# Key rotary embedding: half swap moved from DMA to the Scalar engine, with the products and final combine reworked

A Trainium2 kernel in raw Bass, reviewed for correctness before it was run.

## The reference

~~~python
import numpy as np
import jax
import jax.numpy as jnp
def _softmax(x, axis=-1):
    return jax.nn.softmax(x, axis=axis)
def _gelu(x):
    return jax.nn.gelu(x, approximate=True)
def _silu(x):
    return jax.nn.silu(x)
def _sigmoid(x):
    return jax.nn.sigmoid(x)
def _layernorm(x, axis=-1, eps=1e-05):
    m = jnp.mean(x, axis=axis, keepdims=True)
    v = jnp.var(x, axis=axis, keepdims=True)
    return (x - m) / jnp.sqrt(v + eps)
def _scatter_add(tgt, idx, src, axis=0):
    return tgt.at[idx].add(src)
def _segment_sum(src, seg, n):
    return jax.ops.segment_sum(src, seg, n)
kernel_name = 'mk_xattn_ffn_d1_seqx_r8_18c863'
def setup_inputs(seed: int=0):
    np.random.seed(seed)
    _w = jnp.asarray
    def _rec_inputs():
        import jax
        import jax.numpy as jnp
        _rk = jax.random.key(seed)
        x = 7.22e-05 + 1 * jax.random.normal(jax.random.fold_in(_rk, 1), (8, 128, 512), jnp.float32)
        _lenS = 128 - jax.random.randint(jax.random.fold_in(_rk, 7), (8,), 0, max(1, 128 // 4) + 1, jnp.int32)
        _lenS2 = 128 - jax.random.randint(jax.random.fold_in(_rk, 8), (8,), 0, max(1, 128 // 4) + 1, jnp.int32)
        _ctx_4096P = jax.random.normal(jax.random.fold_in(_rk, 11), (8, 16, 512), jnp.float32)
        _ctx_4096c = jax.random.dirichlet(jax.random.fold_in(_rk, 511), 0.3 * jnp.ones((16,), jnp.float32), (8, 128))
        _ctx_4096t = jnp.einsum('bsk,bkd->bsd', _ctx_4096c, _ctx_4096P)
        _ctx_4096t = _ctx_4096t * jax.lax.rsqrt(jnp.mean(jnp.square(_ctx_4096t)) + 1e-12) * 0.953939
        ctx_4096 = 4.13588e-05 + 0.999923 * (_ctx_4096t + 0.3 * jax.random.normal(jax.random.fold_in(_rk, 611), (8, 128, 512), jnp.float32))
        _validS = jnp.arange(128)[None, :] < _lenS[:, None]
        _validS2 = jnp.arange(128)[None, :] < _lenS2[:, None]
        _causal = jnp.tril(jnp.ones((128, 128), dtype=bool))
        mask_1x1xSxS2_bk0 = jnp.logical_not(jnp.broadcast_to(_validS2[0:1, None, None, :], (1, 1, 128, 128)))
        return (x, ctx_4096, mask_1x1xSxS2_bk0)
    x, ctx_4096, mask_1x1xSxS2_bk0 = _rec_inputs()
    def _L0_xattn_setup():
        import jax, jax.numpy as jnp
        import numpy as np
        B, T, D_MODEL = (1, 256, 512)
        NUM_Q_HEADS, NUM_KV_HEADS, KEY_SIZE = (32, 8, 128)
        ATTN_MULT = 0.08838834764831845
        MAX_ATTN_VAL = 30.0
        def rotate_half(x):
            x1, x2 = jnp.split(x, 2, axis=-1)
            return jnp.concatenate((-x2, x1), axis=-1)
        def apply_rope(x):
            b, t, h, d = x.shape
            exponents = jnp.arange(0, d, 2, dtype=jnp.float32)
            inv_freq = 1.0 / 10000.0 ** (exponents / d)
            pos = jnp.arange(t, dtype=jnp.float32)
            phase = pos[:, None] * inv_freq[None, :]
            phase = jnp.tile(phase, (1, 2))[None, :, None, :]
            return (x * jnp.cos(phase) + rotate_half(x) * jnp.sin(phase)).astype(x.dtype)
        key = jax.random.key(seed)
        ks = jax.random.split(key, 8)
        query = jax.random.normal(ks[0], (B, T, D_MODEL), dtype=jnp.float32)
        kk = jax.random.normal(ks[1], (B, T, D_MODEL), dtype=jnp.float32)
        vv = jax.random.normal(ks[2], (B, T, D_MODEL), dtype=jnp.float32)
        mask = jnp.tril(jnp.ones((T, T), dtype=bool))[None, None, :, :]
        s = 0.02
        Wq = jax.random.normal(ks[3], (D_MODEL, NUM_Q_HEADS * KEY_SIZE), dtype=jnp.float32) * s
        Wk = jax.random.normal(ks[4], (D_MODEL, NUM_KV_HEADS * KEY_SIZE), dtype=jnp.float32) * s
        Wv = jax.random.normal(ks[5], (D_MODEL, NUM_KV_HEADS * KEY_SIZE), dtype=jnp.float32) * s
        Wo = jax.random.normal(ks[6], (NUM_Q_HEADS * KEY_SIZE, D_MODEL), dtype=jnp.float32) * s
        return {'query': query, 'key': kk, 'value': vv, 'mask': mask, 'Wq': Wq, 'Wk': Wk, 'Wv': Wv, 'Wo': Wo}
    _L0_xattn_all = _L0_xattn_setup()
    _L0_xattn_in = {k: v for k, v in _L0_xattn_all.items() if k in ('Wq', 'Wk', 'Wv', 'Wo')}
    del _L0_xattn_all
    def _L0_ffn_setup():
        import jax, jax.numpy as jnp
        import numpy as np
        NF4_CODE = jnp.array([-1.0, -0.6961928009986877, -0.5250730514526367, -0.39491748809814453, -0.28444138169288635, -0.18477343022823334, -0.09105003625154495, 0.0, 0.07958029955625534, 0.16093020141124725, 0.24611230194568634, 0.33791524171829224, 0.44070982933044434, 0.5626170039176941, 0.7229568362236023, 1.0], dtype=jnp.float32)
        BLOCKSIZE = 64
        def nf4_quant_dequant(w):
            shape = w.shape
            flat = w.reshape(-1, BLOCKSIZE)
            absmax = jnp.max(jnp.abs(flat), axis=1, keepdims=True)
            normalized = flat / jnp.where(absmax == 0, 1.0, absmax)
            bounds = (NF4_CODE[:-1] + NF4_CODE[1:]) * 0.5
            idx = jnp.searchsorted(bounds, normalized)
            return (NF4_CODE[idx] * absmax).reshape(shape)
        key = jax.random.key(seed)
        k1, k2, k3, kx = jax.random.split(key, 4)
        D, H = (512, 1376)
        scale = 0.02
        w1 = jax.random.normal(k1, (H, D), jnp.float32) * scale
        w2 = jax.random.normal(k2, (H, D), jnp.float32) * scale
        w3 = jax.random.normal(k3, (D, H), jnp.float32) * scale
        x = jax.random.normal(kx, (2, 256, D), jnp.float32)
        return {'x': x, 'w1': w1, 'w2': w2, 'w3': w3}
    _L0_ffn_all = _L0_ffn_setup()
    _L0_ffn_in = {k: v for k, v in _L0_ffn_all.items() if k in ('w1', 'w2', 'w3')}
    del _L0_ffn_all
    return {'x': x, 'ctx_4096': ctx_4096, 'mask_1x1xSxS2_bk0': mask_1x1xSxS2_bk0, 'L0_xattn_Wq': _L0_xattn_in['Wq'], 'L0_xattn_Wk': _L0_xattn_in['Wk'], 'L0_xattn_Wv': _L0_xattn_in['Wv'], 'L0_xattn_Wo': _L0_xattn_in['Wo'], 'L0_ffn_w1': _L0_ffn_in['w1'], 'L0_ffn_w2': _L0_ffn_in['w2'], 'L0_ffn_w3': _L0_ffn_in['w3']}
def reference(x, ctx_4096, mask_1x1xSxS2_bk0, L0_xattn_Wq, L0_xattn_Wk, L0_xattn_Wv, L0_xattn_Wo, L0_ffn_w1, L0_ffn_w2, L0_ffn_w3):
    import jax
    import jax.numpy as jnp
    def _L0_xattn_ref(query, key, value, mask, Wq, Wk, Wv, Wo):
        import jax, jax.numpy as jnp
        import numpy as np
        B, T, D_MODEL = (1, 256, 512)
        NUM_Q_HEADS, NUM_KV_HEADS, KEY_SIZE = (32, 8, 128)
        ATTN_MULT = 0.08838834764831845
        MAX_ATTN_VAL = 30.0
        def rotate_half(x):
            x1, x2 = jnp.split(x, 2, axis=-1)
            return jnp.concatenate((-x2, x1), axis=-1)
        def apply_rope(x):
            b, t, h, d = x.shape
            exponents = jnp.arange(0, d, 2, dtype=jnp.float32)
            inv_freq = 1.0 / 10000.0 ** (exponents / d)
            pos = jnp.arange(t, dtype=jnp.float32)
            phase = pos[:, None] * inv_freq[None, :]
            phase = jnp.tile(phase, (1, 2))[None, :, None, :]
            return (x * jnp.cos(phase) + rotate_half(x) * jnp.sin(phase)).astype(x.dtype)
        b, t, _ = query.shape
        d = KEY_SIZE
        h, kv_h = (NUM_Q_HEADS, NUM_KV_HEADS)
        g = h // kv_h
        q = (query @ Wq).reshape(b, t, h, d)
        k = (key @ Wk).reshape(b, t, kv_h, d)
        v = (value @ Wv).reshape(b, t, kv_h, d)
        q = apply_rope(q)
        k = apply_rope(k)
        q = q.reshape(b, t, kv_h, g, d)
        logits = jnp.einsum('btkgd,bTkd->bkgtT', q, k).astype(jnp.float32)
        logits = logits * ATTN_MULT
        logits = MAX_ATTN_VAL * jnp.tanh(logits / MAX_ATTN_VAL)
        m = mask[:, :, None, :, :]
        logits = jnp.where(m, logits, -1e+30)
        weights = jax.nn.softmax(logits, axis=-1).astype(query.dtype)
        attn = jnp.einsum('bkgtT,bTkd->btkgd', weights, v)
        attn = attn.reshape(b, t, h * d)
        return attn @ Wo
    def _L0_ffn_ref(x, w1, w2, w3):
        import jax, jax.numpy as jnp
        import numpy as np
        NF4_CODE = jnp.array([-1.0, -0.6961928009986877, -0.5250730514526367, -0.39491748809814453, -0.28444138169288635, -0.18477343022823334, -0.09105003625154495, 0.0, 0.07958029955625534, 0.16093020141124725, 0.24611230194568634, 0.33791524171829224, 0.44070982933044434, 0.5626170039176941, 0.7229568362236023, 1.0], dtype=jnp.float32)
        BLOCKSIZE = 64
        def nf4_quant_dequant(w):
            shape = w.shape
            flat = w.reshape(-1, BLOCKSIZE)
            absmax = jnp.max(jnp.abs(flat), axis=1, keepdims=True)
            normalized = flat / jnp.where(absmax == 0, 1.0, absmax)
            bounds = (NF4_CODE[:-1] + NF4_CODE[1:]) * 0.5
            idx = jnp.searchsorted(bounds, normalized)
            return (NF4_CODE[idx] * absmax).reshape(shape)
        dq1 = nf4_quant_dequant(w1)
        dq2 = nf4_quant_dequant(w2)
        dq3 = nf4_quant_dequant(w3)
        gate = jnp.einsum('bsd,hd->bsh', x, dq1)
        up = jnp.einsum('bsd,hd->bsh', x, dq2)
        h = jax.nn.silu(gate) * up
        return jnp.einsum('bsh,dh->bsd', h, dq3)
    x = x + _L0_xattn_ref(_layernorm(x, axis=-1), ctx_4096, ctx_4096, mask_1x1xSxS2_bk0, L0_xattn_Wq, L0_xattn_Wk, L0_xattn_Wv, L0_xattn_Wo)
    x = x + _L0_ffn_ref(_layernorm(x, axis=-1), L0_ffn_w1, L0_ffn_w2, L0_ffn_w3)
    return x
_drawn_inputs = setup_inputs
def setup_inputs(seed=0):
    import zlib
    import numpy as np
    out = dict(_drawn_inputs(seed))
    spreads = {}
    factors = {}
    for name, (base, spread) in spreads.items():
        noise = np.random.default_rng([zlib.crc32(name.encode()), seed]).standard_normal(out[name].shape)
        drawn = base * np.exp(spread * noise) if base else spread * noise
        out[name] = jnp.asarray(drawn.astype(out[name].dtype))
    for name, factor in factors.items():
        out[name] = (out[name] * factor).astype(out[name].dtype)
    return out
~~~

## The kernel before

This version passed the check below.

Parts that the change does not touch are left out, as marked.

~~~python
import numpy as np
import concourse.bass as bass
import concourse.mybir as mybir
B, S, D = 8, 128, 512
TOK = B * S
KT = D // 128
NKV, G, DH = 8, 4, 128
NQ = NKV * G
HID = 1376
HT = -(-HID // 128)
HLAST = HID - 128 * (HT - 1)
BLK = 64
W3_RUNS = [[(0, 5), (21, 27)], [(5, 11), (27, 32)], [(11, 16), (32, 38)], [(16, 21), (38, 43)]]
NFW = 11 * D
CH = 22 * BLK
MULT, CAP = 0.08838834764831845, 30.0
EPS = 1e-5
NF4_CODE = [-1.0, -0.6961928009986877, -0.5250730514526367, -0.39491748809814453, -0.28444138169288635,
            -0.18477343022823334, -0.09105003625154495, 0.0, 0.07958029955625534, 0.16093020141124725,
            0.24611230194568634, 0.33791524171829224, 0.44070982933044434, 0.5626170039176941,
            0.7229568362236023, 1.0]
def nf4_constants():
# ... lines 23 to 33 left out
def build(nc, x_d, ctx_t, wk_d, wv_d, wq_d, wo_d, nf_d, mask_t, table_d, out_d):
    from contextlib import ExitStack
    f32, f32r, u8 = mybir.dt.float32, mybir.dt.float32r, mybir.dt.uint8
    ALU, ACT, AX = mybir.AluOpType, mybir.ActivationFunctionType, mybir.AxisListType
    BOUNDS, STEPS = nf4_constants()
    ctx = ExitStack()
    with ctx:
        def sem(name):
            return ctx.enter_context(nc.semaphore(name))
        def sb(name, shape, dt=f32, where=ctx):
            return where.enter_context(nc.sbuf_tensor(name, shape, dt))
# ... lines 45 to 85 left out
        vcur = sb("vcur", [128, B, DH + 1])
        sw = sb("sw", [128, 2, 512])
        eb = sb("eb", [128, 2, 512])
        qT = sb("qT", [128, 2, G, 512])
        with ExitStack() as ffn:
            nfw = sb("nfw", [128, CH], f32, ffn)
        wqh = sb("wqh", [128, G, KT, 128], f32r)
        wql = sb("wql", [128, G, KT, 128], f32r)
# ... lines 94 to 103 left out
        with ExitStack() as loop:
            nfq = sb("nfq", [128, 5, CH], u8, loop)
        vst = sb("vst", [128, 4, 512])
        with ExitStack() as context:
            cth = sb("cth", [128, KT, TOK], f32r, context)
            ctl = sb("ctl", [128, KT, TOK], f32r, context)
        with ExitStack() as loop:
            cs_loop = sb("cs_loop", [128, 2, 2, 512], f32, loop)
            nfx = sb("nfx", [128, CH], f32, loop)
        sb("ffn_place", [128, 6144])
        with ExitStack() as ffn:
            nfy = sb("nfy", [128, CH], f32, ffn)
        woh1 = sb("woh1", [128, G, D], f32r)
        with ExitStack() as start:
# ... lines 118 to 120 left out
        ks_d = nc.dram_tensor("ks_scratch", (NKV, 2, 128, 512), f32, kind="Internal").ap()
        vs_d = nc.dram_tensor("vs_scratch", (NKV, 2, 128, B // 2, DH), f32, kind="Internal").ap()
        dq12 = nc.dram_tensor("dq12_scratch", (128, 2 * NFW), f32, kind="Internal").ap()
        dq3 = nc.dram_tensor("dq3_scratch", (128, NFW), f32, kind="Internal").ap()
        bank = [ctx.enter_context(nc.psum_tensor(f"bank{i}", [128, 512], f32)) for i in range(5)]
        avp = ctx.enter_context(nc.psum_tensor("avp", [128, 2, 512], f32))
        trp = ctx.enter_context(nc.psum_tensor("trp", [128, 512], f32))
        prj, prj2, lgp = [bank[0], bank[1]], [bank[2], bank[3]], bank[4]
        trg = [trp, lgp]
        tab_in, mask_in, x_in = sem("tab_in"), sem("mask_in"), sem("x_in")
        piece_in = [sem(f"piece_in{i}") for i in range(4)]
        early_in = [sem(f"early_in{i}") for i in range(8)]
        piece_hi, piece_lo, piece_lo_dve = sem("piece_hi"), sem("piece_lo"), sem("piece_lo_dve")
        k_out = [sem(f"k_out{i}") for i in range(8)]
        v_out = [sem(f"v_out{i}") for i in range(4)]
        k_in = [sem("k_in0"), sem("k_in1")]
        v_in = [sem("v_in0"), sem("v_in1")]
        nf_in, nf_max, nf_norm, nf_above = sem("nf_in"), sem("nf_max"), sem("nf_norm"), sem("nf_above")
        nf_acc, nf_scaled, nf_out = sem("nf_acc"), sem("nf_scaled"), sem("nf_out")
        consts, masks, mask_count = sem("consts"), sem("masks"), sem("mask_count")
        ln_var, ln_guess, ln_step = sem("ln_var"), sem("ln_guess"), sem("ln_step")
        xn_done, xt_done, xt_hi, xt_lo = sem("xn_done"), sem("xt_done"), sem("xt_hi"), sem("xt_lo")
        proj_done, cs_done, roped = sem("proj_done"), sem("cs_done"), sem("roped")
        swapped = [sem("swapped0"), sem("swapped1")]
        vproj_done, v_copied = sem("vproj_done"), sem("v_copied")
        logits_done, tanh_done, exp_done, weights_done = (sem("logits_done"), sem("tanh_done"), sem("exp_done"),
                                                          sem("weights_done"))
        av_done, recip_done, an_done = sem("av_done"), sem("recip_done"), sem("an_done")
        at_done, at_hi, at_lo = sem("at_done"), sem("at_hi"), sem("at_lo")
        out_done, y_done = sem("out_done"), sem("y_done")
        wt_done, wt_hi, wt_lo = sem("wt_done"), sem("wt_hi"), sem("wt_lo")
        gate_done, silu_done, h_done, h_hi, h_lo = (sem("gate_done"), sem("silu_done"), sem("h_done"), sem("h_hi"),
                                                    sem("h_lo"))
        mask_step = sem("mask_step")
        down_done, final_done, stored = sem("down_done"), sem("final_done"), sem("stored")
        block = ctx.enter_context(nc.Block())
        def wait(eng, what, value):
            if not isinstance(value, int) or value > 0:
                eng.wait_ge(what, value)
        NSTEP = NKV * B
        NUNIT = NKV * 2 * G
        AHEAD = 6
        def unit_parts(u):
            return u // 8, u % 8 // 4, u % 4
        NK = 16
        WQ0, WO0 = 24, 28
        FIRST_POOL = (0, 3, 6, 8, 10, 16, 18, 20, 22, 24, 26)
        NF_BUF = [nfa, nfv, nfx]
        def nf_bufs(c):
            if c == 0:
                return nfv, nfa
            if c > NKV:
                return [(nfw, nfa), (nfv, nfy), (nfa, nfv)][c - NKV - 1]
            return NF_BUF[(2 * c - 4) % 3], NF_BUF[(2 * c - 3) % 3]
        def nf_stored(c):
            return 32 + 16 * c if c <= NKV else 32 * (c - NKV) + 32 + 16 * NKV
        def products(ru, slot):
            return (cs_start if ru < NK + AHEAD else cs_loop)[:, slot, :, :]
        def split(eng, n):
            if n <= WO0:
# ... lines 181 to 200 left out
        STAGED = 20
        UNITS = [(0, 0), (1, 0), (0, 1), (1, 1)] + [(t, half) for t in range(2, HT) for half in range(2)]
# ... lines 203 to 226 left out
        def wt_bank(n):
            return prj[n % 2] if n < 2 else trg[n % 2]
        def xt_bank(b):
            return prj[b % 2][:, :] if b < 4 else avp[:, b % 2, :]
        @block.sync
        def _(sp):
# ... lines 233 to 235 left out
            def first_piece(n):
# ... lines 237 to 242 left out
                else:
                    src = wk_d[max(0, n - 4)]
                dst, arrived, _ = source(n)
                sp.dma_start(dst, src).then_inc(arrived, 16)
            def nf_load(c):
                if c == 1:
                    sp.wait_ge(nf_above, 15)
                else:
                    sp.wait_ge(nf_out, nf_stored(c - 2))
                sp.dma_start(nf_bufs(c)[0][:, :], nf_d[:, c * CH:(c + 1) * CH]).then_inc(nf_in, 16)
            def nf_store(c):
                sp.wait_ge(nf_scaled, c + 1)
                acc = nf_bufs(c)[1]
                if 1 <= c <= NKV:
                    sp.dma_start(dq12[:, (c - 1) * CH:c * CH], acc[:, :]).then_inc(nf_out, 16)
                    return
                at = 0
                for lo, hi in W3_RUNS[max(0, c - NKV)]:
                    sp.dma_start(dq3[:, 0:4 * HID].rearrange("p (a e) -> p a e", a=2)[:, :, lo * BLK:hi * BLK],
                                 acc[:, :].rearrange("p (a e) -> p a e", a=2)[:, :, at * BLK:(at + hi - lo) * BLK])\
                        .then_inc(nf_out, 16)
                    at += hi - lo
            def swap(ru, slot):
                sp.wait_ge(cs_done, ru + 1)
                wait(sp, roped, ru - 1)
                part = products(ru, slot)
                sp.dma_start(sw[0:64, slot, :], part[64:128, 1, :]).then_inc(swapped[slot], 16)
                sp.dma_start(sw[64:128, slot, :], part[0:64, 1, :]).then_inc(swapped[slot], 16)
            def query_swap(u):
                if u < NUNIT:
                    swap(NK + u, u % 2)
            def k_store(u):
                wait(sp, roped, u + 1)
                sp.dma_start(ks_d[u % 8, u // 8], qT[:, u % 8 // 4, u % 4, :]).then_inc(k_out[u % 8], 16)
            for n in range(5):
                first_piece(n)
            sp.dma_start(tab[:, :, :], table_d).then_inc(tab_in, 16)
            sp.dma_start(mt8[:, :], mask_t).then_inc(mask_in, 16)
            for n in range(5, 16):
                first_piece(n)
            for u in range(NK):
                swap(u, u % 2)
                if u > 0:
                    k_store(u - 1)
                for n in {6: (16, 17), 7: (18, 19), 14: (20,), 15: (21, 22)}.get(u, ()):
                    first_piece(n)
            k_store(NK - 1)
            for n in range(23, 28):
                first_piece(n)
            for v in range(16):
                if v == 14:
                    nf_load(1)
                if v == 5:
                    for n in range(28, 32):
                        piece(n, wo_d[n - WO0], n % 4)
                if v == 8:
                    for i in range(8):
                        wait(sp, k_out[i], 32)
                    for i in range(4):
                        wait(sp, v_out[i], 16)
                    wait(sp, consts, 2)
                    sp.dma_start(kcur[:, 0, :], ks_d[0, 0]).then_inc(k_in[0], 16)
                    sp.dma_start(vcur[:, 0:4, 0:DH], vs_d[0, 0]).then_inc(v_in[0], 16)
# ... lines 306 to 320 left out
            def head(kv):
                last = kv == NKV - 1
                for b in range(B):
# ... lines 324 to 342 left out
                    if last and b == 2:
                        sp.wait_ge(proj_done, NK + NUNIT)
                        nf_load(NKV + 1)
                    if last and b == 3:
# ... lines 347 to 386 left out
        def _(pe):
# ... lines 388 to 398 left out
            def q_unit(u):
                kv, half, g = unit_parts(u)
                if half == 0:
                    split(pe, WQ0 + g + 1 if kv == 0 else 8 * kv + 25 + g)
                wait(pe, cs_done, NK + u - 1)
                o, cs = prj[u % 2][:, :], slice(half * 512, (half + 1) * 512)
                for k in range(KT):
                    nc.tensor.matmul(o, wqh[:, g, k, :], xh[:, k, cs], start=k == 0, stop=False)
                    nc.tensor.matmul(o, wqh[:, g, k, :], xl[:, k, cs], start=False, stop=False)
                    last = nc.tensor.matmul(o, wql[:, g, k, :], xh[:, k, cs], start=False, stop=k == KT - 1)
                last.then_inc(proj_done, 1)
            def out_unit(j):
                kv, b = j // B, j % B
# ... lines 412 to 430 left out
            for u in range(NK):
                half, kv = u // 8, u % 8
                if u > 0:
                    split(pe, 5 + u if half == 0 else 16)
                wait(pe, cs_done, u - 1)
                cs = slice(half * 512, (half + 1) * 512)
                wh, wl, o = wch[kv // 4][:, kv % 4, :], wcl[kv // 4][:, kv % 4, :], prj[u % 2][:, :]
                for k in range(KT):
# ... lines 439 to 443 left out
                    last = nc.tensor.matmul(o, wl[:, ks], cth[:, k, cs], start=False, stop=k == KT - 1)
                last.then_inc(proj_done, 1)
                if u == 7:
                    pe.wait_ge(masks, 1)
# ... lines 448 to 452 left out
            def logits(j):
                kv, h, s = j // B, j % B // 4, j % 4
                if s == 0:
                    pe.wait_ge(roped, NK + 8 * kv + 4 * h + 4)
                    pe.wait_ge(k_in[h], 16 * kv + 16)
                wait(pe, tanh_done, j)
                nc.tensor.matmul(lgp[:, :], kcur[:, h, s * 128:(s + 1) * 128],
                                 qT[:, h, :, s * 128:(s + 1) * 128], start=True, stop=True).then_inc(logits_done, 1)
            for v in range(16):
                c, b = v // B, v % B
# ... lines 463 to 506 left out
            def weight_transposes(n):
                pe.wait_ge(piece_in[n % 4], 16 * (STAGED + n // 4 + 1))
                if n < 2:
                    pe.wait_ge(cs_done, NK + NUNIT)
                elif n == 2:
                    pe.wait_ge(at_lo, NKV * B)
# ... lines 513 to 517 left out
            def token_transposes(b):
# ... lines 519 to 523 left out
                if b in (2, 3, 6, 7):
                    pe.wait_ge(xt_lo, B + b - 1)
                transpose4(xt_bank(b), lambda k: sw[:, b % 2, k * 128:(k + 1) * 128]).then_inc(xt_done, 1)
            logits(1)
            for kv in range(NKV):
# ... lines 529 to 568 left out
            def down(b, n, o):
# ... lines 570 to 573 left out
                return nc.tensor.matmul(o, al, w3h[0:p, n, :], start=False, stop=n == HT - 1)
            outs = [prj[0], prj[1], prj2[0], prj2[1]]
            w3_transposes(0)
            w3_transposes(1)
# ... lines 578 to 592 left out
        def _(act):
            def nf_above_bound(c, i):
                if i == 0:
                    act.wait_ge(nf_norm, c + 1)
                n = 15 * c + i
                if n == 15:
                    for k in range(4):
                        act.wait_ge(v_out[k], 64)
                wait(act, nf_acc, n - 4 if 0 < c < 11 else n - 1)
                nc.scalar.activation(nf_mask(c, i), nf_bufs(c)[0][:, :], ACT.Sign, bias=bnd[:, i:i + 1])\
                    .then_inc(nf_above, 1)
            def high(n):
                slot = n % 4
                act.wait_ge(piece_in[slot], 16 * (n // 4 - 1))
                if n < 36:
                    hi = woh0[:, slot, :] if n < 32 else flat(wqh[:, slot, :, :])
                    act.wait_ge(*((vproj_done, 8) if n < 32 else (proj_done, NK + 5 + slot)))
                else:
                    kv = (n - 32) // 8
                    if n % 8 < 4:
                        hi = flat(wqh[:, slot, :, :])
                        act.wait_ge(proj_done, NK + 8 * kv + 5 + slot)
                    else:
                        hi = woh[(kv + 1) % 2][:, slot, :]
                        act.wait_ge(*((out_done, 8 * kv) if kv > 0 else (vproj_done, 16)))
                nc.scalar.activation(hi, stage[:, slot, :], ACT.Copy).then_inc(piece_hi, 1)
            def flat(ap):
                return ap.rearrange("p k n -> p (k n)")
            def first_hi(n):
                src, arrived, value = source(n)
                if 16 <= n < WQ0:
                    act.wait_ge(proj_done, 12 if n < 20 else 16)
                act.wait_ge(arrived, value)
                nc.scalar.activation(parts(n)[0], src, ACT.Copy).then_inc(piece_hi, 1)
            def first_token_hi(i):
                act.wait_ge(xt_done, i + 1)
                nc.scalar.activation(xh[:, :, i * 128:(i + 1) * 128],
                                     trp[:, :].rearrange("p (k t) -> p k t", k=KT), ACT.Copy).then_inc(xt_hi, 1)
            for n in range(16):
                first_hi(n)
                if n == 9:
                    act.dma_start(y[:, :, :], x_d.rearrange("b s d -> s b d")).then_inc(x_in, 16)
            act.dma_start(nfv[:, :], nf_d[:, 0:CH]).then_inc(nf_in, 16)
            for u in range(10, NK):
                first_token_hi(u - 10)
                if u >= 12:
                    first_hi(u + 4)
            act.wait_ge(consts, 3)
            for v in range(16):
                act.wait_ge(vproj_done, v + 1)
                wait(act, v_out[v % 4], 16 * (v // 4))
                nc.scalar.activation(vst[:, v % 4, :], prj2[v % 2][:, :], ACT.Copy).then_inc(v_copied, 1)
                if v < 2:
                    first_token_hi(6 + v)
                for n in range(20 + 2 * v, 22 + 2 * v) if v < 4 else ():
                    first_hi(n)
                for i in nf_values(v + 1):
                    nf_above_bound(0, i)
                if 9 <= v < 13:
                    high(28 + v - 9)
            def weights(j):
                act.wait_ge(logits_done, j + 1)
                wait(act, av_done, j - 1)
                nc.scalar.activation(eb[:, j % 2, :], lgp[:, :], ACT.Tanh, scale=MULT / CAP).then_inc(tanh_done, 1)
                act.wait_ge(tanh_done, j + 1)
                nc.scalar.activation(eb[:, j % 2, :], eb[:, j % 2, :], ACT.Exp, scale=CAP).then_inc(exp_done, 1)
            def head(kv):
                last = kv == NKV - 1
                for b in range(B):
# ... lines 662 to 667 left out
                    if j + 2 < NSTEP:
                        weights(j + 2)
                    act.wait_ge(at_done, j + 1)
                    wait(act, out_done, j - 3)
                    nc.scalar.activation(ath[:, j % 4, :], trp[:, :], ACT.Copy).then_inc(at_hi, 1)
                    for c, i in signs[1:]:
                        nf_above_bound(c, i)
# ... lines 675 to 682 left out
            def weight_hi(n):
                act.wait_ge(wt_done, n + 1)
                if n >= 4:
                    act.wait_ge(gate_done, units_of(n // 2 - 2))
                nc.scalar.activation(wgh[:, n // 2 % 2, n % 2, :, :],
                                     wt_bank(n)[:, :].rearrange("p (k h) -> p k h", k=KT), ACT.Copy).then_inc(wt_hi, 1)
            def token_hi(b):
                act.wait_ge(xt_done, B + b + 1)
                nc.scalar.activation(xh[:, :, b * 128:(b + 1) * 128],
                                     xt_bank(b).rearrange("p (k t) -> p k t", k=KT), ACT.Copy).then_inc(xt_hi, 1)
            def silu(n):
                act.wait_ge(gate_done, n + 1)
                wait(act, h_done, n - 1)
                nc.scalar.activation(sg[:, n % 2, :], prj[n % 2][:, :], ACT.Silu).then_inc(silu_done, 1)
            def hidden_hi(n):
                t, half = UNITS[n]
                act.wait_ge(h_done, n + 1)
                nc.scalar.activation(hh[:, t, half * 512:(half + 1) * 512], hf[:, n % 2, :], ACT.Copy).then_inc(h_hi, 1)
            weights(0)
            weights(1)
# ... lines 703 to 725 left out
            for n in range(HT):
                m = 2 * HT + n
                p = 128 if n < HT - 1 else HLAST
                act.wait_ge(wt_done, m + 1)
                if n == 0:
                    act.wait_ge(gate_done, 2 * HT)
                if 1 <= n < 3:
                    for c, i in nf_signs(NSTEP + 2 * HT + n - 1):
                        nf_above_bound(c, i)
                nc.scalar.activation(w3h[0:p, n, :].rearrange("h (a r q) -> h a q r", a=2, q=2),
                                     trg[m % 2][0:p, :].rearrange("h (a q r) -> h a q r", a=2, q=2), ACT.Copy)\
                    .then_inc(wt_hi, 1)
        @block.vector
        def _(dve):
# ... lines 740 to 743 left out
            def spread(ap):
                return ap.rearrange("p (b o) -> p b o", o=1).to_broadcast([128, CH // BLK, BLK])
            def nf_prepare(c):
                dve.wait_ge(nf_in, 16 * c + 16)
                wait(dve, nf_scaled, c - 1)
                wait(dve, nf_norm, c)
# ... lines 750 to 756 left out
            def nf_add(c, i):
                n, acc = 15 * c + i, nf_bufs(c)[1]
                dve.wait_ge(nf_above, n + 1)
                if i == 0:
                    if c == 1:
                        dve.wait_ge(vproj_done, 16)
                    if c == NKV + 2:
                        dve.wait_ge(out_done, NSTEP)
                    op = nc.vector.tensor_scalar(acc[:, :], nf_mask(c, i), STEPS[0], NF4_CODE[0], ALU.mult, ALU.add)
                else:
                    dve.wait_ge(nf_acc, n)
                    op = nc.vector.scalar_tensor_tensor(acc[:, :], nf_mask(c, i), STEPS[i], acc[:, :],
                                                        ALU.mult, ALU.add)
                op.then_inc(nf_acc, 1)
            def rope_parts(ru, slot, both):
                dve.wait_ge(proj_done, ru + 1)
                wait(dve, roped, ru - 1)
                nc.vector.tensor_tensor(
                    products(ru, slot).rearrange("p c (b t) -> p c b t", b=4),
                    prj[slot][:, :].rearrange("p (o b t) -> p o b t", o=1, b=4).to_broadcast([128, 2, 4, S]),
                    both.rearrange("p c (o t) -> p c o t", o=1).to_broadcast([128, 2, 4, S]), ALU.mult)\
                    .then_inc(cs_done, 1)
            nc.vector.memset(ones[:, :], 1.0).then_inc(consts, 1)
            nc.vector.memset(vcur[:, :, :], 1.0).then_inc(consts, 1)
            for i in range(15):
                last = nc.vector.memset(bnd[:, i:i + 1], -BOUNDS[i])
            last.then_inc(consts, 1)
            nc.vector.memset(half_neg[:, :], -0.5).then_inc(consts, 1)
            def first_low(n):
                dve.wait_ge(piece_hi, n + 1)
                hi, lo = parts(n)
                nc.vector.tensor_tensor(lo, source(n)[0], as_f32(hi), ALU.subtract).then_inc(piece_lo_dve, 1)
            for n in (1, 2, 4):
                first_low(n)
            dve.wait_ge(mask_in, 16)
            nc.vector.tensor_copy(maskf[:, :], mt8[:, :]).then_inc(masks, 1)
            def mask_tables():
                dve.wait_ge(mask_count, 1)
                nc.vector.tensor_scalar(nomask[:, :], trp[:, 0:S], 0.5, None, ALU.is_lt).then_inc(mask_step, 1)
                nc.vector.tensor_scalar(keep[:, :], trp[:, 0:S], 0.5, None, ALU.is_gt).then_inc(mask_step, 1)
                dve.wait_ge(mask_step, 2)
                nc.vector.tensor_tensor(maskf[:, :], maskf[:, :], nomask[:, :], ALU.add)
                nc.vector.tensor_tensor(csq[:, 0, :], tab[:, 0, :], keep[:, :], ALU.mult)
                nc.vector.tensor_tensor(csq[:, 1, :], tab[:, 1, :], keep[:, :], ALU.mult).then_inc(masks, 1)
            def ln_moments(k, tokens, ahead=0):
                for b in tokens[ahead:]:
# ... lines 803 to 811 left out
            def ln_rstd(k, tokens):
                bs = slice(tokens[0], tokens[-1] + 1)
                dve.wait_ge(ln_guess, k + 1)
                nc.vector.tensor_tensor(corr[:, bs], guess[:, bs], guess[:, bs], ALU.mult).then_inc(ln_step, 1)
                dve.wait_ge(ln_step, 6 * k + 3)
                nc.vector.tensor_tensor(corr[:, bs], corr[:, bs], veps[:, bs], ALU.mult).then_inc(ln_step, 1)
                dve.wait_ge(ln_step, 6 * k + 4)
                nc.vector.tensor_scalar(corr[:, bs], corr[:, bs], -0.5, 1.5, ALU.mult, ALU.add).then_inc(ln_step, 1)
                dve.wait_ge(ln_step, 6 * k + 5)
                nc.vector.tensor_tensor(rstd[:, bs], guess[:, bs], corr[:, bs], ALU.mult).then_inc(ln_step, 1)
                dve.wait_ge(ln_step, 6 * k + 6)
            def ln_stats(k, tokens):
                ln_moments(k, tokens)
                ln_rstd(k, tokens)
            def normalise(b, to):
                nc.vector.tensor_scalar(to[:, b % 2, :], y[:, b, :], mv[:, b, 0:1], rstd[:, b:b + 1],
                                        ALU.subtract, ALU.mult).then_inc(xn_done, 1)
            def token_lo(b, round, src):
                dve.wait_ge(xt_hi, 8 * round + b + 1)
                ts = slice(b * 128, (b + 1) * 128)
                nc.vector.tensor_tensor(xl[:, :, ts], src.rearrange("p (k t) -> p k t", k=KT),
                                        as_f32(xh[:, :, ts]), ALU.subtract).then_inc(xt_lo, 1)
            def token(i):
                token_lo(i, 0, trp[:, :])
                if i + 2 < B:
                    dve.wait_ge(xt_done, i + 1)
                    normalise(i + 2, nrm)
            dve.wait_ge(tab_in, 16)
            for u in range(NK):
                rope_parts(u, u % 2, tab[:, 0:2, :])
                for n in {0: (5,), 1: (7,), 2: (9, 12), 3: (11, 13), 4: (14,), 5: (15,)}.get(u, ()):
                    first_low(n)
                if u == 5:
                    dve.wait_ge(x_in, 16)
                    for b in range(4):
                        nc.vector.bn_stats(stat[:, b, :], y[:, b, :])
                if u == 6:
                    ln_moments(0, range(B), 4)
                if u == 7:
                    ln_rstd(0, range(B))
                    normalise(0, nrm)
                    normalise(1, nrm)
                if u == 8:
                    mask_tables()
                if u >= 10:
                    token(u - 10)
                if u in (13, 14):
                    first_low(2 * u - 9)
            nf_prepare(0)
            for v in range(16):
                if v < 2:
                    token(6 + v)
                if 1 <= v < 5:
                    first_low(19 + 2 * v)
# ... lines 866 to 868 left out
                if u is not None:
                    rope_parts(NK + u, u % 2, csq[:, :, :])
            def add_out(unit):
                dve.wait_ge(out_done, unit + 1)
                nc.vector.tensor_tensor(y[:, unit % 8, :], prj2[unit % 2][:, :], y[:, unit % 8, :], ALU.add)\
                    .then_inc(y_done, 1)
            def head(kv):
                last = kv == NKV - 1
                for b in range(B):
# ... lines 878 to 884 left out
                    nc.vector.tensor_tensor(
                        nrm[:, b % 2, :].rearrange("p (a c d) -> p a c d", a=2, c=2),
                        avp[:, :, 0:2 * (DH + 1)].rearrange("p a (c d) -> p a c d", c=2)[:, :, :, 0:DH],
                        rs[:, :].rearrange("p (a c o) -> p a c o", a=2, c=2).to_broadcast([128, 2, 2, DH]),
                        ALU.mult).then_inc(an_done, 1)
                    adds = nf_adds(j)
                    before = max(1, len(adds) - 1)
# ... lines 892 to 896 left out
                    if u < NUNIT:
                        rope_parts(NK + u, u % 2, csq[:, :, :])
                    for c, i in adds[before:]:
                        nf_add(c, i)
# ... lines 901 to 903 left out
                    nc.vector.tensor_tensor(atl[:, j % 4, :], trp[:, :], as_f32(ath[:, j % 4, :]),
                                            ALU.subtract).then_inc(at_lo, 1)
                    if last and b == 4:
                        dve.wait_ge(y_done, NSTEP - 5)
                        dve.wait_ge(roped, NK + NUNIT)
                        ln_stats(1, range(0, 2))
                        normalise(0, sw)
                        normalise(1, sw)
                    if last and b == 5:
# ... lines 913 to 924 left out
            def weight_lo(n):
                dve.wait_ge(wt_hi, n + 1)
                nc.vector.tensor_tensor(wgl[:, n // 2 % 2, n % 2, :, :],
                                        wt_bank(n)[:, :].rearrange("p (k h) -> p k h", k=KT),
                                        as_f32(wgh[:, n // 2 % 2, n % 2, :, :]), ALU.subtract).then_inc(wt_lo, 1)
            for kv in range(NKV):
                head(kv)
            add_out(NSTEP - 2)
            dve.wait_ge(y_done, NSTEP - 1)
            ln_stats(3, range(4, 6))
            normalise(4, sw)
            normalise(5, sw)
            weight_lo(2)
            weight_lo(3)
# ... lines 939 to 941 left out
            for b in range(4, 6):
                token_lo(b, 1, xt_bank(b))
                normalise(b + 2, sw)
            def hidden(n):
                dve.wait_ge(silu_done, n + 1)
                wait(dve, h_lo, n - 1)
                nc.vector.tensor_tensor(hf[:, n % 2, :], prj2[n % 2][:, :], sg[:, n % 2, :], ALU.mult)\
                    .then_inc(h_done, 1)
            for n in range(len(UNITS)):
# ... lines 951 to 965 left out
            for n in range(HT):
# ... lines 967 to 970 left out
                    dve.wait_ge(h_lo, 2 * HT)
                if 1 <= n < 3:
                    for c, i in nf_adds(NSTEP + 2 * HT + n - 1):
                        nf_add(c, i)
                nc.vector.tensor_tensor(w3l[0:p, n, :].rearrange("h (a r q) -> h a q r", a=2, q=2),
                                        trg[m % 2][0:p, :].rearrange("h (a q r) -> h a q r", a=2, q=2),
                                        as_f32(w3h[0:p, n, :]).rearrange("h (a r q) -> h a q r", a=2, q=2),
                                        ALU.subtract).then_inc(wt_lo, 1)
            outs = [prj[0], prj[1], prj2[0], prj2[1]]
            for b in range(B):
                dve.wait_ge(down_done, b + 1)
                nc.vector.tensor_tensor(y[:, b, :], outs[b % 4][:, :], y[:, b, :], ALU.add).then_inc(final_done, 1)
        @block.gpsimd
        def _(pool):
            def low(slot, hi, lo, n):
                pool.wait_ge(piece_hi, n + 1)
                nc.gpsimd.tensor_tensor(lo, stage[:, slot, :], hi.bitcast(f32), ALU.subtract).then_inc(piece_lo, 1)
            def flat(ap):
                return ap.rearrange("p k n -> p (k n)")
            def rope(ru, slot, dst):
                pool.wait_ge(cs_done, ru + 1)
                pool.wait_ge(swapped[slot], 32 * (ru // 2 + 1))
                nc.gpsimd.tensor_tensor(dst, products(ru, slot)[:, 0, :], sw[:, slot, :], ALU.add).then_inc(roped, 1)
            def first_low(n):
                pool.wait_ge(piece_hi, n + 1)
                hi, lo = parts(n)
                nc.gpsimd.tensor_tensor(lo, source(n)[0], hi.bitcast(f32), ALU.subtract).then_inc(piece_lo, 1)
            def power(k, tokens):
                pool.wait_ge(ln_var, k + 1)
                bs = slice(tokens[0], tokens[-1] + 1)
                nc.gpsimd.tensor_tensor(guess[:, bs], veps[:, bs], half_neg[:, bs], ALU.pow).then_inc(ln_guess, 1)
            def nf_blocks(buf, by):
                blocks = buf[:, :].rearrange("p (b e) -> p b e", e=BLK)
                return nc.gpsimd.tensor_tensor(blocks, blocks, by.rearrange("p (b o) -> p b o", o=1)
                                               .to_broadcast([128, CH // BLK, BLK]), ALU.mult)
            def nf_normalise(c):
                pool.wait_ge(nf_max, 3 * c + 3)
                nf_blocks(nf_bufs(c)[0], nfr[:, :]).then_inc(nf_norm, 1)
            def nf_rescale(c):
                pool.wait_ge(nf_acc, 15 * c + 15)
                nf_blocks(nf_bufs(c)[1], nfm[:, c % 2, :]).then_inc(nf_scaled, 1)
            for n in (0, 3, 6):
                first_low(n)
            for u in range(NK):
                if u >= 8:
                    pool.wait_ge(k_out[u - 8], 16)
                rope(u, u % 2, qT[:, u % 8 // 4, u % 4, :])
                for n in {0: (8,), 2: (10,), 12: (16,), 13: (18,)}.get(u, ()):
                    first_low(n)
                if u == 5:
                    power(0, range(B))
            first_low(20)
            nf_normalise(0)
            for n in (22, 24, 26):
                first_low(n)
            pool.wait_ge(masks, 2)
            def query_rope(u):
                kv, half, g = unit_parts(u)
                if u < 8:
                    pool.wait_ge(k_out[u], 32)
                else:
                    pool.wait_ge(logits_done, 8 * (kv - 1) + 4 * half + 4)
                rope(NK + u, u % 2, qT[:, half, g, :])
            def mask(j):
                pool.wait_ge(exp_done, j + 1)
                part = eb[:, j % 2, :].rearrange("p (g t) -> p g t", g=G)
                nc.gpsimd.tensor_tensor(part, part,
                                        maskf[:, :].rearrange("p (o t) -> p o t", o=1).to_broadcast([128, G, S]),
                                        ALU.mult).then_inc(weights_done, 1)
            for u in range(AHEAD):
                if u == 5:
# ... lines 1042 to 1074 left out
            for n, (t, half) in enumerate(UNITS):
                cs = slice(half * 512, (half + 1) * 512)
                pool.wait_ge(h_hi, n + 1)
                nc.gpsimd.tensor_tensor(hl[:, t, cs], hf[:, n % 2, :], hh[:, t, cs].bitcast(f32), ALU.subtract)\
                    .then_inc(h_lo, 1)
                for c in nf_prepares(NSTEP + n):
# ... lines 1081 to 1084 left out
def kernel(x, ctx_4096, mask_1x1xSxS2_bk0, L0_xattn_Wq, L0_xattn_Wk, L0_xattn_Wv, L0_xattn_Wo,
# ... lines 1086 to 1104 left out
    phase = np.tile(np.arange(S, dtype=np.float32)[None, :] * inv[:, None], (2, 1)).astype(np.float32)
# ... lines 1106 to 1110 left out
    args = [nc.dram_tensor(name, a.shape, mybir.dt.from_np(a.dtype), kind="ExternalInput").ap()
            for name, a in arrays.items()]
    out = nc.dram_tensor("out", (B, S, D), mybir.dt.float32, kind="ExternalOutput").ap()
# ... lines 1114 to 1117 left out
~~~

## The change

The key path no longer sends its sine product through two SBUF-to-SBUF DMAs per unit to exchange the halves. The Scalar engine copies the projection out of PSUM with its halves exchanged while the Vector engine forms the cosine product. The Vector engine then multiplies the swapped copy by the sine table, and GpSimd subtracts the two products. This takes DMA latency out of the 16 key units and lets splitting work fill the gap between the two products.

~~~diff
--- before.py
+++ after.py
@@ -150,9 +150,9 @@
         out_done, y_done = sem("out_done"), sem("y_done")
         wt_done, wt_hi, wt_lo = sem("wt_done"), sem("wt_hi"), sem("wt_lo")
         gate_done, silu_done, h_done, h_hi, h_lo = (sem("gate_done"), sem("silu_done"), sem("h_done"), sem("h_hi"),
                                                     sem("h_lo"))
-        mask_step = sem("mask_step")
+        mask_step, key_swapped = sem("mask_step"), sem("key_swapped")
         down_done, final_done, stored = sem("down_done"), sem("final_done"), sem("stored")
         block = ctx.enter_context(nc.Block())
         def wait(eng, what, value):
             if not isinstance(value, int) or value > 0:
@@ -280,9 +280,8 @@
             sp.dma_start(mt8[:, :], mask_t).then_inc(mask_in, 16)
             for n in range(5, 16):
                 first_piece(n)
             for u in range(NK):
-                swap(u, u % 2)
                 if u > 0:
                     k_store(u - 1)
                 for n in {6: (16, 17), 7: (18, 19), 14: (20,), 15: (21, 22)}.get(u, ()):
                     first_piece(n)
@@ -627,15 +626,26 @@
             def first_token_hi(i):
                 act.wait_ge(xt_done, i + 1)
                 nc.scalar.activation(xh[:, :, i * 128:(i + 1) * 128],
                                      trp[:, :].rearrange("p (k t) -> p k t", k=KT), ACT.Copy).then_inc(xt_hi, 1)
-            for n in range(16):
+            def key_swap(u):
+                act.wait_ge(proj_done, u + 1)
+                wait(act, cs_done, u - 1)
+                nc.scalar.activation(sw[0:64, u % 2, :], prj[u % 2][64:128, :], ACT.Copy)
+                nc.scalar.activation(sw[64:128, u % 2, :], prj[u % 2][0:64, :], ACT.Copy).then_inc(key_swapped, 1)
+            for n in range(12):
                 first_hi(n)
                 if n == 9:
                     act.dma_start(y[:, :, :], x_d.rearrange("b s d -> s b d")).then_inc(x_in, 16)
-            act.dma_start(nfv[:, :], nf_d[:, 0:CH]).then_inc(nf_in, 16)
-            for u in range(10, NK):
-                first_token_hi(u - 10)
+            for u in range(NK):
+                key_swap(u)
+                if u < 2:
+                    first_hi(2 * u + 12)
+                    first_hi(2 * u + 13)
+                if u == 1:
+                    act.dma_start(nfv[:, :], nf_d[:, 0:CH]).then_inc(nf_in, 16)
+                if u >= 10:
+                    first_token_hi(u - 10)
                 if u >= 12:
                     first_hi(u + 4)
             act.wait_ge(consts, 3)
             for v in range(16):
@@ -775,8 +785,21 @@
                     products(ru, slot).rearrange("p c (b t) -> p c b t", b=4),
                     prj[slot][:, :].rearrange("p (o b t) -> p o b t", o=1, b=4).to_broadcast([128, 2, 4, S]),
                     both.rearrange("p c (o t) -> p c o t", o=1).to_broadcast([128, 2, 4, S]), ALU.mult)\
                     .then_inc(cs_done, 1)
+            def key_cos(u):
+                dve.wait_ge(proj_done, u + 1)
+                wait(dve, roped, u - 1)
+                nc.vector.tensor_tensor(products(u, u % 2)[:, 0, :].rearrange("p (b t) -> p b t", b=4),
+                                        prj[u % 2][:, :].rearrange("p (b t) -> p b t", b=4),
+                                        tab[:, 0, :].rearrange("p (o t) -> p o t", o=1).to_broadcast([128, 4, S]),
+                                        ALU.mult)
+            def key_sin(u):
+                dve.wait_ge(key_swapped, u + 1)
+                nc.vector.tensor_tensor(products(u, u % 2)[:, 1, :].rearrange("p (b t) -> p b t", b=4),
+                                        sw[:, u % 2, :].rearrange("p (b t) -> p b t", b=4),
+                                        tab[:, 1, :].rearrange("p (o t) -> p o t", o=1).to_broadcast([128, 4, S]),
+                                        ALU.mult).then_inc(cs_done, 1)
             nc.vector.memset(ones[:, :], 1.0).then_inc(consts, 1)
             nc.vector.memset(vcur[:, :, :], 1.0).then_inc(consts, 1)
             for i in range(15):
                 last = nc.vector.memset(bnd[:, i:i + 1], -BOUNDS[i])
@@ -837,11 +860,12 @@
                     dve.wait_ge(xt_done, i + 1)
                     normalise(i + 2, nrm)
             dve.wait_ge(tab_in, 16)
             for u in range(NK):
-                rope_parts(u, u % 2, tab[:, 0:2, :])
+                key_cos(u)
                 for n in {0: (5,), 1: (7,), 2: (9, 12), 3: (11, 13), 4: (14,), 5: (15,)}.get(u, ()):
                     first_low(n)
+                key_sin(u)
                 if u == 5:
                     dve.wait_ge(x_in, 16)
                     for b in range(4):
                         nc.vector.bn_stats(stat[:, b, :], y[:, b, :])
@@ -988,10 +1012,14 @@
             def flat(ap):
                 return ap.rearrange("p k n -> p (k n)")
             def rope(ru, slot, dst):
                 pool.wait_ge(cs_done, ru + 1)
-                pool.wait_ge(swapped[slot], 32 * (ru // 2 + 1))
+                pool.wait_ge(swapped[slot], 32 * ((ru - NK) // 2 + 1))
                 nc.gpsimd.tensor_tensor(dst, products(ru, slot)[:, 0, :], sw[:, slot, :], ALU.add).then_inc(roped, 1)
+            def key_rope(u, dst):
+                pool.wait_ge(cs_done, u + 1)
+                part = products(u, u % 2)
+                nc.gpsimd.tensor_tensor(dst, part[:, 0, :], part[:, 1, :], ALU.subtract).then_inc(roped, 1)
             def first_low(n):
                 pool.wait_ge(piece_hi, n + 1)
                 hi, lo = parts(n)
                 nc.gpsimd.tensor_tensor(lo, source(n)[0], hi.bitcast(f32), ALU.subtract).then_inc(piece_lo, 1)
@@ -1013,9 +1041,9 @@
                 first_low(n)
             for u in range(NK):
                 if u >= 8:
                     pool.wait_ge(k_out[u - 8], 16)
-                rope(u, u % 2, qT[:, u % 8 // 4, u % 4, :])
+                key_rope(u, qT[:, u % 8 // 4, u % 4, :])
                 for n in {0: (8,), 2: (10,), 12: (16,), 13: (18,)}.get(u, ()):
                     first_low(n)
                 if u == 5:
                     power(0, range(B))
~~~

## The check

The check is the build for the chip, then a run in the instruction-level simulator with its race detector on. The run must end, and the outputs must be finite and agree with the reference within bounds. The ways it can end:

A. it passes
B. a data race: two accesses to the same memory (SBUF, PSUM or DRAM) that nothing orders, a PSUM bank conflict among them
C. a semaphore race: a wait that different increments can meet, or an increment or clear that is not ordered with a wait and can change what the wait sees
D. deadlock or hang: instructions wait on each other for ever, whether the build finds the cycle, the simulator stops, or the run times out
E. NaN or inf turns up in an output or on the way
F. wrong values: finite, but they differ from the reference by more than the check allows
G. a read of memory that was never written or still holds another tile's data, or an access out of bounds
H. the build refuses the kernel: no space, an operand or instruction that the hardware rules do not allow, or a check of the builder such as low-precision accumulation
I. the chip stops the program with an error

## The review, before the run

**Least trusted: `prj[u % 2]` in PSUM.** PE writes it and signals `proj_done`. It now has readers on two engines.
- ACT runs `key_swap(u)`: `act.wait_ge(proj_done, u + 1)`, then copies `prj[u % 2][64:128, :]` and `[0:64, :]`.
- DVE runs `key_cos(u)`: `dve.wait_ge(proj_done, u + 1)`, then reads all 128 partitions of the same bank.

The other waits are `cs_done >= u-1` on ACT and `roped >= u-1` on DVE. Both concern unit u-2, so neither orders the two reads of unit u. `key_swapped` is awaited only in `key_sin`, after `key_cos` has been issued. For u=2, both engines are released by `proj_done = 3`.

No byte is written, so the values are right under an ordinary race rule. However, the Trainium skill's PSUM page says ScalarE and VectorE must not access one bank and quadrant at the same time, and that read against read was measured to collide. The old key path had one DVE instruction reading this bank. The visible ACT and DVE pairs elsewhere are ordered or use separate banks: `token_lo` waits for `xt_hi`, `weight_lo` waits for `wt_hi`, and `silu` and `hidden` read `prj` and `prj2`. No line closes this case. Whether the detector counts two reads as a bank conflict is the open question.

**PSUM reuse by PE: safe.** Unit u+2 waits for `cs_done >= u+1`. That needs `key_sin(u)`, which waited for `key_swapped >= u+1` and follows `key_cos(u)` in DVE order. `q_unit(0)` needs 15 and `q_unit(1)` needs 16, so both are covered.

**`sw`: safe.** ACT rewrites slot u%2 after `cs_done >= u-1`, so `key_sin(u-2)` has read it. The first query swap waits for `cs_done >= 17`, which is past every key use.

**Products: safe.** `key_cos` waits for `roped >= u-1` before it overwrites channel 0, and `key_sin` follows in order. The increment on `key_sin` covers `key_cos`, as the last operation of `mask_tables` already covers the earlier ones. The second ACT copy covers the first in the same way.

**Counts: safe.** Key units no longer increment `swapped`, and the wait became `32 * ((ru - NK) // 2 + 1)`. Query 0 and query 1 each wait for 32 on their own slot, and each swap adds 32. `cs_done` and `roped` still rise once per unit.

**SP order after dropping `swap`: safe.** Before `first_piece(16)`, `k_store(5)` waits for `roped >= 6`. That implies `key_sin(5)`, and `first_low(15)` comes before it. Before piece 20, `roped >= 14` puts GpSimd past `first_low(16)`. Before 21 and 22, `roped >= 15` covers lows 17 and 18.

**Deadlock: none found.**
- `key_swap(0)` follows `first_hi(0..11)`. Unit 0 needs only the first pieces, whose lows come before the loops.
- DVE trip 2 needs high 12, done in ACT trip 0. Trip 4 needs high 14, done in ACT trip 1.
- GpSimd trip 13 needs high 18 from ACT trip 14. That trip needs `proj_done` 15, for which PE needs `cs_done` only at 13.

**Numerics: safe.** The old code formed `prj*tab1`, swapped it and added, so the sine table is positive in the low half and negative in the high half. The new code multiplies the swapped projection by the unswapped table. The sign is therefore reversed, and `ALU.subtract` restores it: x1·cos − x2·sin and x2·cos + x1·sin. Copies are fp32.

**Shapes: safe.** Halves start at partitions 0 and 64, and the DVE inputs in SBUF start in the same quadrant. Broadcasts match existing forms. There is one extra semaphore.

A 0.43, B 0.47, C 0.01, D 0.03, E 0.01, F 0.02, G 0.01, H 0.01, I 0.01

Forecast: B

## The result

The version failed with a data race.

~~~text
PsumBankConflict: PSUM bank conflict (core 0): Activation READ(bank0) and the earlier DVE READ(bank0) both use PSUM bank 0, partitions 64-95, and nothing orders them: the earlier instruction is DVE instruction #23 and engine Activation is only synchronized with DVE instructions through #21. Two engines may not access one 2048-byte PSUM bank within the same 32-partition quadrant at the same time, reads included and whether or not their bytes overlap (here partitions 0-127 on DVE and 64-127 on Activation): the bank is one single-ported RAM per partition and the hardware does not arbitrate. On trn2 the NEFF runs to completion and NRT reports TRAINIUM_NC_ERROR_TYPE_PSUM_COLLISION (NRT_EXEC_COMPLETED_WITH_ERR, code 1004), a colliding read can return corrupted data and a colliding Activation or DVE write is mostly dropped; measured for every pairing of a PE write, an Activation read or write and a DVE read or write in one block, clean across quadrants and across banks. Order the two with a semaphore wait, or put them on different banks. (neuron-cc's scheduler fences such pairs, in a pass concourse does not run; Tile serializes the accesses to each PSUM bank.)
Prior Instruction I-6597 : DVE TensorTensor wait:S[proj_done]>=1 out=[dt.float32@cs_start_set:[[2048, 128], [1, 512]]] in=[dt.float32@bank0_set:[[512, 128], [1, 512]], dt.float32@tab_set:[[384, 128], [0, 4], [1, 128]]] op=AluOpType.mult 
Current Instruction I-5135 : ACT Activation wait:S[proj_done]>=1 out=[dt.float32@sw_set:[[1024, 64], [1, 512]]] in=[dt.float32@bank0_set+32768:[[512, 64], [1, 512]], 0, 1, 0] func=ActivationFunctionType.Copy 
~~~

## The repair

A later version passed the same check. Against the failing version:

~~~diff
--- before.py
+++ after.py
@@ -781,26 +781,25 @@
             def rope_parts(ru, slot, both):
                 dve.wait_ge(proj_done, ru + 1)
                 wait(dve, roped, ru - 1)
                 nc.vector.tensor_tensor(
                     products(ru, slot).rearrange("p c (b t) -> p c b t", b=4),
                     prj[slot][:, :].rearrange("p (o b t) -> p o b t", o=1, b=4).to_broadcast([128, 2, 4, S]),
                     both.rearrange("p c (o t) -> p c o t", o=1).to_broadcast([128, 2, 4, S]), ALU.mult)\
                     .then_inc(cs_done, 1)
             def key_cos(u):
-                dve.wait_ge(proj_done, u + 1)
+                dve.wait_ge(key_swapped, u + 1)
                 wait(dve, roped, u - 1)
                 nc.vector.tensor_tensor(products(u, u % 2)[:, 0, :].rearrange("p (b t) -> p b t", b=4),
                                         prj[u % 2][:, :].rearrange("p (b t) -> p b t", b=4),
                                         tab[:, 0, :].rearrange("p (o t) -> p o t", o=1).to_broadcast([128, 4, S]),
                                         ALU.mult)
             def key_sin(u):
-                dve.wait_ge(key_swapped, u + 1)
                 nc.vector.tensor_tensor(products(u, u % 2)[:, 1, :].rearrange("p (b t) -> p b t", b=4),
                                         sw[:, u % 2, :].rearrange("p (b t) -> p b t", b=4),
                                         tab[:, 1, :].rearrange("p (o t) -> p o t", o=1).to_broadcast([128, 4, S]),
                                         ALU.mult).then_inc(cs_done, 1)
             nc.vector.memset(ones[:, :], 1.0).then_inc(consts, 1)
             nc.vector.memset(vcur[:, :, :], 1.0).then_inc(consts, 1)
             for i in range(15):
                 last = nc.vector.memset(bnd[:, i:i + 1], -BOUNDS[i])
             last.then_inc(consts, 1)
@@ -856,21 +855,21 @@
                                         as_f32(xh[:, :, ts]), ALU.subtract).then_inc(xt_lo, 1)
             def token(i):
                 token_lo(i, 0, trp[:, :])
                 if i + 2 < B:
                     dve.wait_ge(xt_done, i + 1)
                     normalise(i + 2, nrm)
             dve.wait_ge(tab_in, 16)
             for u in range(NK):
                 key_cos(u)
+                key_sin(u)
                 for n in {0: (5,), 1: (7,), 2: (9, 12), 3: (11, 13), 4: (14,), 5: (15,)}.get(u, ()):
                     first_low(n)
-                key_sin(u)
                 if u == 5:
                     dve.wait_ge(x_in, 16)
                     for b in range(4):
                         nc.vector.bn_stats(stat[:, b, :], y[:, b, :])
                 if u == 6:
                     ln_moments(0, range(B), 4)
                 if u == 7:
                     ln_rstd(0, range(B))
                     normalise(0, nrm)
~~~

## Which parts matter

Each of these was run through the same check:

- only the part of the repair at lines 790 to 790 (from `dve.wait_ge(proj_done, u + 1)`) of the failing version: passed the check
- only the part of the repair at lines 797 to 797 (from `dve.wait_ge(key_swapped, u + 1)`) of the failing version: read memory that it had not written, or went out of bounds ("RuntimeError: Attempt to read data for sbuf tensor sw (id: 44) accessed memory that's uninitialized")
- only the part of the repair at lines 865 to 867 (from `for n in {0: (5,), 1: (7,), 2: (9, 12), 3: (11, 13), 4: (14,), 5: (15,`) of the failing version: failed with a data race, as before

## Why

**The fault.** Two engines read one projection bank for the same unit with nothing between them. In `key_cos(u)` DVE waits with `dve.wait_ge(proj_done, u + 1)` and reads all of `prj[u % 2]`. In `key_swap(u)` ACT waits with `act.wait_ge(proj_done, u + 1)` and reads `prj[u % 2][64:128, :]`, then `[0:64, :]`. The same PE increment releases both. The wait that does link the engines for unit u, `dve.wait_ge(key_swapped, u + 1)`, stands in `key_sin`. DVE issues that after `key_cos`, so it cannot hold the cosine read back.

**The message.** Both printed instructions carry `wait:S[proj_done]>=1`, so u + 1 = 1 and the trip is u = 0, on `prj[0]`, which is bank 0. The ACT input starts at `bank0_set+32768`. With 512 elements per partition that is partition 64, so it is the first of the two copies. At u = 0 the helper `wait` emits nothing for `roped >= -1` or `cs_done >= -1`, so `proj_done` is the only wait that either function emits before its read. Earlier waits in each engine's program, such as `dve.wait_ge(tab_in, 16)`, do not order the two reads.

The instruction numbers agree, counting compute instructions from 1 and assuming the left-out lines at the head of the DVE block emit none.
- The memsets of `ones`, `vcur`, the 15 `bnd` columns and `half_neg` are #1 to #18.
- `first_low` of 1, 2 and 4 are #19 to #21.
- The copy to `maskf` is #22 and `key_cos(0)` is #23.

ACT knows DVE "through #21". This fits knowledge that arrives through PE, whose matmuls need those low pieces. That link is inferred, since the PE lines that wait for those pieces are left out.

The two accesses are both reads and no byte is at risk of being overwritten. The conflict is over the bank itself: the message calls it one single-ported RAM per partition and applies the rule per 32-partition quadrant.

**The repair.** Line 790 decides: `key_cos` now waits for `key_swapped >= u + 1`. That part alone passed. The increment sits on the second ACT copy and ACT runs in order, so both copies are finished before DVE reads the bank. The dropped `proj_done` wait is still implied, because ACT itself waited for it.

The other direction was already ordered. ACT's next use of the same bank, in `key_swap(u+2)`, waits for `cs_done >= u + 1`, which `key_sin(u)` raises after `key_cos(u)`. Units u and u + 1 use different banks. The new wait is therefore a real ordering and not a silencing of the check.

The removal of the wait at line 797 has no part in the cure. Applied alone it let `key_sin` read `sw` before ACT had written it, and the run stopped on uninitialised `sw`. Once line 790 is in, the wait in `key_sin` is redundant, so removing it is a tidy-up.

Moving `key_sin` ahead of the `first_low` calls also has no part in the cure. Alone it raced as before. With `key_cos` already waiting for the swap, there is no longer a gap for those calls to fill.

**What is not settled.** Only trip 0 was reported. The later key units have the same form, but no run shows them failing. The runs do not show how far the two reads overlap in time, or what the new serialisation costs. Ordering the pair the other way, with ACT waiting for the cosine read on a new semaphore, is not run.

## On a chip

Yes, where the two reads overlap in time: the Trainium skill's PSUM page records ScalarE and VectorE reads of one bank and quadrant raising PSUM_COLLISION on every execute tried, with colliding readers mostly getting wrong data while the run completes with status 1004. The tool message gives the same status and says a colliding read can return corrupted data. Nothing shown measures this kernel on a chip, so how often its reads would overlap is open.

## The review in hindsight

The forecast was right and named the exact pair. The deciding step was to take every wait on the two readers and ask which unit each concerns: "Both concern unit u-2, so neither orders the two reads of unit u", followed by the remark that `key_swapped` is awaited only in `key_sin`. It also cited the rule that makes two reads a conflict.

The weak point is the confidence. It put 0.43 on a pass and left "Whether the detector counts two reads as a bank conflict" open. The page it cited measures exactly that pairing as an error on the chip, though nothing printed before the run states the detector's own rule on two reads. The surrounding code did not settle it: `token_lo` and `weight_lo` wait for the ACT read of the same bank through `xt_hi` and `wt_hi`, but they also read what ACT wrote, so they need those waits for the data in any case.

It worked the example at u = 2. Trip 0 is plainer, since `wait` emits nothing there and `proj_done` is the one wait each function makes before its read, and that is where the run stopped.

Its closed points on counts, SP order, sign and deadlock agree with the evidence: changing line 790 alone was enough to pass.

## What to carry to other kernels

When work on a matmul result is divided between ScalarE and VectorE, treat the PSUM bank as a resource to be ordered, even if both engines only read it. Two waits on the same producer semaphore release both readers together and order nothing between them. Check that the semaphore joining the two readers is awaited before the second engine's first access to the bank, not merely before it uses the first engine's output. When a wait is moved earlier, remove the old one only once the new one is in place: removing it alone here exposed an unwritten buffer.
